# A change to a kernel

A Trainium2 kernel in Tile. Each change is traced through the code before it is run; then its result is given, and at the end why.

## The inputs

From the reference program:

~~~python
kernel_name = 'mk_gnn_resnorm_d1_gnn_r8_99b27d'
_drawn_inputs = setup_inputs
def setup_inputs(seed: int=0):
    np.random.seed(seed)
    _w = jnp.asarray
    def _rec_inputs():
        import jax
        import jax.numpy as jnp
        _gk = jax.random.key(seed)
        x = -0.0003713 + 1 * jax.random.normal(jax.random.fold_in(_gk, 1), (6250, 128), jnp.float32)
        _s = jax.random.randint(jax.random.fold_in(_gk, 2), (100000,), 0, 6250, jnp.int32)
        _d = jax.random.randint(jax.random.fold_in(_gk, 3), (100000,), 0, 6250, jnp.int32)
        _loop = jnp.arange(6250, dtype=jnp.int32)
        src = jnp.concatenate([_s, _d, _loop])
        dst = jnp.concatenate([_d, _s, _loop])
        _o = jnp.argsort(dst, stable=True)
        src = src[_o]
        dst = dst[_o]
        edge_attr_128 = 5.93493e-05 + 1.00006 * jax.random.normal(jax.random.fold_in(_gk, 11), (206250, 128), jnp.float32)
        return (x, src, dst, edge_attr_128)
    x, src, dst, edge_attr_128 = _rec_inputs()
    def _L0_gnn_setup():
        import jax, jax.numpy as jnp
        import numpy as np
        N_NODES = 12500
        N_EDGES = 75000
        HIDDEN = 128
        key = jax.random.key(seed)
        ks = jax.random.split(key, 12)
        s = 0.05
        x = jax.random.normal(ks[0], (N_NODES, HIDDEN), dtype=jnp.float32)
        edge_index = jax.random.randint(ks[1], (2, N_EDGES), 0, N_NODES, dtype=jnp.int64)
        edge_features = jax.random.normal(ks[2], (N_EDGES, HIDDEN), dtype=jnp.float32)
        global_feat = jax.random.normal(ks[3], (1, HIDDEN), dtype=jnp.float32)
        W_c = jax.random.normal(ks[4], (3 * HIDDEN, HIDDEN), dtype=jnp.float32) * s
        b_c = jnp.zeros((HIDDEN,), dtype=jnp.float32)
        W1 = jax.random.normal(ks[5], (HIDDEN, HIDDEN), dtype=jnp.float32) * s
        b1 = jnp.zeros((HIDDEN,), dtype=jnp.float32)
        W2 = jax.random.normal(ks[6], (HIDDEN, HIDDEN), dtype=jnp.float32) * s
        b2 = jnp.zeros((HIDDEN,), dtype=jnp.float32)
        W3 = jax.random.normal(ks[7], (HIDDEN, HIDDEN), dtype=jnp.float32) * s
        b3 = jnp.zeros((HIDDEN,), dtype=jnp.float32)
        return {'x': x, 'edge_index': edge_index, 'edge_features': edge_features, 'global_feat': global_feat, 'W_c': W_c, 'b_c': b_c, 'W1': W1, 'b1': b1, 'W2': W2, 'b2': b2, 'W3': W3, 'b3': b3}
    _L0_gnn_all = _L0_gnn_setup()
    _L0_gnn_in = {k: v for k, v in _L0_gnn_all.items() if k in ('global_feat', 'W_c', 'b_c', 'W1', 'b1', 'W2', 'b2', 'W3', 'b3')}
    del _L0_gnn_all
    return {'x': x, 'src': src, 'dst': dst, 'edge_attr_128': edge_attr_128, 'L0_gnn_global_feat': _L0_gnn_in['global_feat'], 'L0_gnn_W_c': _L0_gnn_in['W_c'], 'L0_gnn_b_c': _L0_gnn_in['b_c'], 'L0_gnn_W1': _L0_gnn_in['W1'], 'L0_gnn_b1': _L0_gnn_in['b1'], 'L0_gnn_W2': _L0_gnn_in['W2'], 'L0_gnn_b2': _L0_gnn_in['b2'], 'L0_gnn_W3': _L0_gnn_in['W3'], 'L0_gnn_b3': _L0_gnn_in['b3']}
def setup_inputs(seed=0):
    import zlib
    import numpy as np
    out = dict(_drawn_inputs(seed))
    spreads = {'L0_gnn_b_c': (0.0, 0.8),
     'L0_gnn_b1': (0.0, 0.8),
     'L0_gnn_b2': (0.0, 0.303),
     'L0_gnn_b3': (0.0, 0.1)}
    factors = {}
    for name, (base, spread) in spreads.items():
        noise = np.random.default_rng([zlib.crc32(name.encode()), seed]).standard_normal(out[name].shape)
        drawn = base * np.exp(spread * noise) if base else spread * noise
        out[name] = jnp.asarray(drawn.astype(out[name].dtype))
    for name, factor in factors.items():
        out[name] = (out[name] * factor).astype(out[name].dtype)
    return out
~~~

## The kernel

This version passes the check below. Lines that stand in the diff are not repeated here, as marked.

~~~python
from contextlib import ExitStack
import concourse.bass as bass
import concourse.tile as tile
from concourse import mybir
from concourse._compat import with_exitstack
F32 = mybir.dt.float32
BF16 = mybir.dt.bfloat16
I32 = mybir.dt.int32
U8 = mybir.dt.uint8
AF = mybir.ActivationFunctionType
ALU = mybir.AluOpType
DVE = mybir.EngineType.DVE
# ... lines 13 to 23 stand in the diff
    tc: tile.TileContext,
    x: bass.AP,
    src: bass.AP,
    edge_attr: bass.AP,
    global_feat: bass.AP,
    w_c: bass.AP,
    b_c: bass.AP,
    w1: bass.AP,
    b1: bass.AP,
    w2: bass.AP,
    b2: bass.AP,
    w3: bass.AP,
    b3: bass.AP,
    out: bass.AP,
):
    nc = tc.nc
    N, D = x.shape
    E = edge_attr.shape[0]
    assert D == P and E >= P
# ... lines 43 to 261 stand in the diff
        away = work.tile([P, 4 * P], F32, name="away")
        nc.scalar.activation(away[:, :w], z_ps[:, :w], AF.Abs, bias=bias)
        nc.scalar.activation(away[:, :w], away[:, :w], AF.Exp, scale=-1.0)
        nc.scalar.activation(away[:, :w], away[:, :w], AF.Ln, bias=ones[:, :1])
        h = work.tile([P, 4 * P], F32, name=name)
        nc.vector.tensor_scalar(h[:, :w], z_ps[:, :w], bias, 0.0, op0=ALU.add, op1=ALU.max)
        nc.vector.tensor_add(h[:, :w], h[:, :w], away[:, :w])
        return h
    def project(wt, rhs, w):
        z_ps = ps.tile([P, 4 * P], F32, name="z_ps", bufs=3)
        nc.tensor.matmul(z_ps[:, :w], wt, rhs, start=True, stop=True)
# ... lines 273 to 278 stand in the diff
                         start=False, stop=True)
        comb = work.tile([P, 4 * P], F32, name="comb")
        nc.scalar.activation(comb[:, :w], comb_ps[:, :w], AF.Identity, bias=c_bias)
        h1 = softplus(project(w_sb["w1"], comb[:, :w], w), cols[:, 1:2], w, "h1")
        h2 = softplus(project(w_sb["w2"], h1[:, :w], w), cols[:, 2:3], w, "h2")
        y = work.tile([P, 4, D], F32, name="y")
        stats = work.tile([P, 4, nc.vector.BN_STATS_DIM], F32, name="stats")
        mv = work.tile([P, 4, nc.vector.BN_AGGR_DIM], F32, name="mv")
        rstd = work.tile([P, 3, 4], F32, name="rstd")
        for q0 in range(0, w, P):
            q, r = q0 // P, min(P, w - q0)
# ... lines 290 to 296 stand in the diff
            if lo == hi:
                continue
            v, g, t = (rstd[:r, i, lo:hi] for i in range(3))
            nc.vector.tensor_scalar(v, mv[:r, lo:hi, 1], EPS, None, op0=ALU.add)
            nc.scalar.activation(g, v, AF.Ln)
            nc.scalar.activation(g, g, AF.Exp, scale=-0.5)
            nc.vector.tensor_mul(t, g, g)
            nc.vector.tensor_mul(t, t, v)
            nc.vector.tensor_scalar(t, t, -0.5, 1.5, op0=ALU.mult, op1=ALU.add)
            nc.vector.tensor_mul(g, g, t)
            for q in range(lo, hi):
                nc.vector.tensor_scalar(y[:r, q, :], y[:r, q, :], mv[:r, q, 0:1],
                                        rstd[:r, 1, q:q + 1], op0=ALU.subtract, op1=ALU.mult)
            m0 = n0 + lo * P
            nc.sync.dma_start(
                out[m0:m0 + (hi - lo) * r, :].rearrange("(b p) d -> p b d", p=r), y[:r, lo:hi, :])
_PRE = "L0_gnn_"
_INS = ["x", "src", "edge_attr_128"] + [
    _PRE + n for n in ("global_feat", "W_c", "b_c", "W1", "b1", "W2", "b2", "W3", "b3")]
def kernel(**inputs):
    import numpy as np
    import concourse.bacc as bacc
    from concourse.bass_utils import run_bass_kernel_spmd
    nc = bacc.Bacc("TRN2", target_bir_lowering=False, num_devices=1)
    arrays, args = {}, []
    for name in _INS:
        a = np.ascontiguousarray(inputs[name])
        arrays[f"in_{name}"] = a
        args.append(nc.dram_tensor(f"in_{name}", a.shape, mybir.dt.from_np(a.dtype),
                                   kind="ExternalInput").ap())
    args.append(nc.dram_tensor("out_0", inputs["x"].shape, F32, kind="ExternalOutput").ap())
    with tile.TileContext(nc) as tc:
        kernel_body(tc, *args)
    r = run_bass_kernel_spmd(nc, [arrays], core_ids=[0])
    return r.results[0]["out_0"]
~~~

## The check

Each version is built for the chip and then run in the instruction-level simulator with its race detector on. The run must end, and the outputs must be finite and agree with the reference within bounds. A version can fail by a data race, a semaphore race, a deadlock, NaN or inf, wrong values, a read of memory that it has not written, or a refusal by the build. The simulator fills memory that was never written with NaN and refuses most reads of bytes that still belong to an earlier tile. Tile gives a tile its slot at its first write; tiles of one tag take their slots in the order in which the code first writes them, while other ready work may be reordered; a deadlock over slots is found when the kernel is built.

## Change 1, to the kernel above

~~~diff
--- before.py
+++ after.py
@@ -13,11 +13,12 @@
 PSUM = bass.MemoryType.PSUM
 P = 128
 LOAD_COLS = 9
-GROUP_COLS = 90
-SUB = 2
-SC = SUB * P
-SC_PER_LOAD = 8
 EPS = 1e-5
+GROUPS = ((64, 1), (192, 2), (384, 2), (384, 2), (288, 2), (144, 2), (92, 1), (64, 1))
+CHUNK_ROWS = 1024
+FILL = 12
+POS_COLS = 8
+ROW_COLS = 64
 @with_exitstack
 def kernel_body(
     ctx: ExitStack,
@@ -43,219 +44,400 @@
     NB = N // P + 1
     T, R = divmod(E, P)
     TC = T + (R > 0)
-    NSC = (E + NB * (SC - 1)) // SC
-    ROWS = NSC * SC
     W = D + 1
+    groups = []
+    c0 = 0
+    for size, sub in GROUPS:
+        c1 = min(TC, c0 + size)
+        if c1 > c0:
+            nsc = ((c1 - c0) * P + NB * (sub * P - 1)) // (sub * P)
+            groups.append((c0, c1, sub, nsc))
+        c0 = c1
+    assert c0 == TC
+    G = len(groups)
+    assert all(nsc * sub * P <= 1 << 16 for _, _, sub, nsc in groups)
+    NSC_MAX = max(g[3] for g in groups)
+    C_MAX = max(g[1] - g[0] for g in groups)
     const = ctx.enter_context(tc.tile_pool(name="const", bufs=1))
-    iota_f = const.tile([P, P], F32, name="iota_f")
-    nc.gpsimd.iota(iota_f, pattern=[[1, P]], base=0, channel_multiplier=0,
+    dram = ctx.enter_context(tc.tile_pool(name="dram", bufs=1, space=bass.MemoryType.DRAM))
+    iota_f = const.tile([P, (G + 1) * P + 1], F32, name="iota_f")
+    nc.gpsimd.iota(iota_f, pattern=[[1, (G + 1) * P + 1]], base=0, channel_multiplier=0,
                    allow_small_or_imprecise_dtypes=True)
     part_f = const.tile([P, 1], F32, name="part_f")
     nc.gpsimd.iota(part_f, pattern=[[0, 1]], base=0, channel_multiplier=1,
                    allow_small_or_imprecise_dtypes=True)
-    ident = const.tile([P, P], F32, name="ident")
-    nc.vector.tensor_scalar(ident, iota_f, part_f, None, op0=ALU.is_equal)
-    after = const.tile([P, P], F32, name="after")
-    nc.vector.tensor_scalar(after, iota_f, part_f, None, op0=ALU.is_gt)
     ones = const.tile([P, P], F32, name="ones")
     nc.vector.memset(ones, 1.0)
-    offs = const.tile([1, NSC], I32, name="offs")
+    ones_h = const.tile([P, P], BF16, name="ones_h")
+    nc.vector.memset(ones_h, 1.0)
+    iota_h = const.tile([P, P], BF16, name="iota_h")
+    nc.vector.tensor_copy(iota_h, iota_f[:, :P])
+    after_h = const.tile([P, P], BF16, name="after_h")
+    nc.vector.tensor_scalar(after_h, iota_f[:, :P], part_f, None, op0=ALU.is_gt)
+    scale_h = const.tile([2, P], BF16, name="scale_h")
+    nc.vector.memset(scale_h, 1.0)
+    nc.vector.memset(scale_h[:1, :], 256.0)
+    ident = const.tile([P, P], F32, name="ident")
+    nc.vector.tensor_scalar(ident, iota_f[:, :P], part_f, None, op0=ALU.is_equal)
     sums_t = const.tile([P, NB * P], F32, name="sums_t")
-    nc.gpsimd.memset(sums_t, 0.0)
+    c_bias = const.tile([P, 1], F32, name="c_bias")
     wc_sb = const.tile([P, 3, D], F32, name="wc_sb")
-    nc.scalar.dma_start(wc_sb, w_c.rearrange("(k p) d -> p k d", p=P))
-    w_sb = {}
-    for name, w in (("w1", w1), ("w2", w2), ("w3", w3)):
-        w_sb[name] = const.tile([P, D], F32, name=f"{name}_sb")
-        nc.scalar.dma_start(w_sb[name], w)
+    w_sb = {n: const.tile([P, D], F32, name=f"{n}_sb") for n in ("w1", "w2", "w3")}
     cols = const.tile([P, 4], F32, name="cols")
-    for i, v in enumerate((b_c, b1, b2, global_feat.rearrange("o d -> (o d)"))):
-        nc.scalar.dma_start(cols[:, i:i + 1], v.rearrange("(p o) -> p o", o=1))
     b3_row = const.tile([1, D], F32, name="b3_row")
-    nc.scalar.dma_start(b3_row, b3.rearrange("(o d) -> o d", o=1))
-    c_bias = const.tile([P, 1], F32, name="c_bias")
-    dram = ctx.enter_context(tc.tile_pool(name="dram", bufs=1, space=bass.MemoryType.DRAM))
-    bucketed = dram.tile([ROWS + NB * SUB * P, W], F32, name="bucketed")
+    x_t = const.tile([P, N], F32, name="x_t")
+    rows_of = [nsc * sub * P for _, _, sub, nsc in groups]
+    place_rows = [rows_of[0]] + [max(rows_of[1 + i::2], default=0) for i in range(2)]
+    places = [dram.tile([r, W], F32, name=f"place{i}") for i, r in enumerate(place_rows) if r]
+    place_of = [0 if g == 0 else 1 + (g - 1) % 2 for g in range(G)]
+    def node_rows_of(pool, engine, n0, n):
+        t = pool.tile([P, 4, D], F32, name="x_sb")
+        if n // P:
+            engine.dma_start(t[:, :n // P, :],
+                             x[n0:n0 + n // P * P, :].rearrange("(b p) d -> p b d", p=P))
+        if n % P:
+            engine.dma_start(t[:n % P, n // P, :], x[n0 + n // P * P:n0 + n, :])
+        return t
     with ExitStack() as phase:
         keep = phase.enter_context(tc.tile_pool(name="keep", bufs=1))
-        scans = phase.enter_context(tc.tile_pool(name="scans", bufs=2))
-        rows_p = phase.enter_context(tc.tile_pool(name="rows", bufs=4))
+        per = phase.enter_context(tc.tile_pool(name="per", bufs=2))
+        hots_p = phase.enter_context(tc.tile_pool(name="in_block", bufs=3))
+        rows_p = phase.enter_context(tc.tile_pool(name="rows", bufs=5))
+        chunks_p = phase.enter_context(tc.tile_pool(name="chunks", bufs=4))
+        hots = phase.enter_context(tc.tile_pool(name="hots", bufs=2))
         ps = phase.enter_context(tc.tile_pool(name="ps", bufs=1, space=PSUM))
         src_i = keep.tile([P, TC], I32, name="src_i")
-        if R:
-            nc.vector.memset(src_i[:, T:TC], 0)
-        nc.sync.dma_start(src_i[:, :T], src[:P * T].rearrange("(p t) -> p t", p=P))
-        if R:
-            nc.sync.dma_start(src_i[:R, T:TC], src[P * T:].rearrange("(p o) -> p o", o=1))
-        ZR = 7
-        zeros = keep.tile([P, ZR * W], F32, name="zeros")
-        nc.gpsimd.memset(zeros, 0.0)
-        tail = (NSC - NB) * SC
-        for r0 in range(tail, ROWS, P * ZR):
-            k = min(ZR, (ROWS - r0) // P)
-            nc.sync.dma_start(
-                bucketed[r0:r0 + P * k, :].rearrange("(p k) c -> p (k c)", p=P),
-                zeros[:, :k * W],
-            )
-        node = keep.tile([P, TC], F32, name="node", tag="t0")
-        wrap = keep.tile([P, TC], F32, name="wrap", tag="t1")
-        nc.vector.tensor_copy(node, src_i)
-        nc.vector.tensor_scalar(wrap, node, 0.0, float(N), op0=ALU.is_lt, op1=ALU.mult)
-        nc.vector.tensor_add(node, node, wrap)
-        nc.vector.tensor_scalar(node, node, -1.0, float(N), op0=ALU.max, op1=ALU.min)
-        nc.vector.tensor_scalar(wrap, node, 0.0, float(N + 1), op0=ALU.is_lt, op1=ALU.mult)
-        nc.vector.tensor_add(src_i, node, wrap)
-        part_i = keep.tile([P, TC], I32, name="part_i", tag="t1")
         block = keep.tile([P, TC], BF16, name="block")
-        nc.vector.tensor_scalar(part_i, src_i, 7, None, op0=ALU.arith_shift_right)
-        nc.vector.tensor_copy(block, part_i)
-        if R:
-            none = keep.tile([P, 1], F32, name="none")
-            nc.vector.tensor_scalar(none, part_f, R - 0.5, 128.0, op0=ALU.is_gt, op1=ALU.mult)
-            nc.vector.tensor_add(block[:, T:TC], block[:, T:TC], none)
-        low_i = keep.tile([P, TC], I32, name="low_i", tag="t0")
         low = keep.tile([P, TC], F32, name="low")
-        nc.vector.tensor_scalar(low_i, src_i, P - 1, None, op0=ALU.bitwise_and)
-        nc.vector.tensor_copy(low, low_i)
-        in_block = keep.tile([P, NB, TC], U8, name="in_block")
-        count = keep.tile([P, NB], F32, name="count")
-        for b in range(NB):
-            nc.vector.tensor_scalar(in_block[:, b, :], block, float(b), None, op0=ALU.is_equal,
-                                    op1=ALU.add, accum_out=count[:, b:b + 1])
-        before_ps = ps.tile([P, NB], F32, name="before_ps")
-        nc.tensor.matmul(before_ps, after, count, start=True, stop=True)
-        total_ps = ps.tile([P, NB], F32, name="total_ps")
-        nc.tensor.matmul(total_ps, ones, count, start=True, stop=True)
-        total = keep.tile([P, NB], F32, name="total")
-        nc.vector.tensor_copy(total, total_ps)
-        size_i = keep.tile([P, NB], I32, name="size_i")
-        nc.vector.tensor_scalar(size_i, total, float(SC - 1), None, op0=ALU.add)
-        nc.vector.tensor_scalar(size_i, size_i, SC.bit_length() - 1, None,
-                                op0=ALU.arith_shift_right)
-        size = keep.tile([P, NB], F32, name="size")
-        nc.vector.tensor_copy(size, size_i)
-        end = keep.tile([P, NB], F32, name="end")
-        nc.vector.tensor_tensor_scan(end, ones[:, :NB], size, 0.0, op0=ALU.mult, op1=ALU.add)
-        start = keep.tile([P, NB], F32, name="start")
-        nc.vector.tensor_sub(start, end, size)
-        nc.vector.tensor_scalar(start, start, float(SC), None, op0=ALU.mult)
-        base = keep.tile([P, NB], F32, name="base")
-        nc.vector.scalar_tensor_tensor(base, start, -1.0, before_ps, op0=ALU.add, op1=ALU.add)
-        pad_f = keep.tile([P, NB, SUB], F32, name="pad_f")
-        pad_end = keep.tile([P, NB], F32, name="pad_end")
-        over = keep.tile([P, NB, SUB], F32, name="over")
-        spare = keep.tile([P, NB, SUB], F32, name="spare")
-        pad_i = keep.tile([P, NB, SUB], I32, name="pad_i")
-        nc.gpsimd.iota(spare, pattern=[[SUB * P, NB], [P, SUB]], base=ROWS, channel_multiplier=1,
-                       allow_small_or_imprecise_dtypes=True)
-        nc.vector.tensor_add(pad_end, start, total)
-        for k in range(SUB):
-            nc.vector.tensor_scalar(pad_f[:, :, k], pad_end, part_f, float(k * P),
-                                    op0=ALU.add, op1=ALU.add)
-            nc.vector.scalar_tensor_tensor(over[:, :, k], end, float(SC), pad_f[:, :, k],
-                                           op0=ALU.mult, op1=ALU.is_le)
-        nc.vector.tensor_sub(spare, spare, pad_f)
-        nc.vector.tensor_mul(spare, spare, over)
-        nc.vector.tensor_add(pad_i, pad_f, spare)
-        end_ps = ps.tile([NB, P], F32, name="end_ps")
-        nc.tensor.transpose(end_ps, end, ident)
-        end_t = keep.tile([NB, 1], F32, name="end_t")
-        nc.vector.tensor_copy(end_t, end_ps[:, :1])
-        chunk_f = keep.tile([NB, NSC], F32, name="chunk_f")
-        nc.gpsimd.iota(chunk_f, pattern=[[1, NSC]], base=0, channel_multiplier=0,
-                       allow_small_or_imprecise_dtypes=True)
-        nc.vector.tensor_scalar(chunk_f, chunk_f, end_t, None, op0=ALU.is_ge)
-        for c0 in range(0, NSC, 512):
-            c1 = min(NSC, c0 + 512)
-            ended = ps.tile([1, 512], F32, name="ended", bufs=2)
-            nc.tensor.matmul(ended[:, :c1 - c0], ones[:NB, :1], chunk_f[:, c0:c1],
-                             start=True, stop=True)
-            nc.vector.tensor_scalar(offs[:, c0:c1], ended[:, :c1 - c0], float(NB - 1), float(P),
-                                    op0=ALU.min, op1=ALU.mult)
-        def scatter(rows, index):
-            s = nc.gpsimd.indirect_dma_start(
-                out=bucketed[:, :], out_offset=bass.IndirectOffsetOnAxis(ap=index, axis=0),
-                in_=rows, in_offset=None)
-            tc.declare_no_dep(s.ins, group="scatter", reason="no two edges have one position")
-            tc.add_to_no_dep_group("scatter", s.ins)
-        for b in range(NB):
-            for k in range(SUB):
-                scatter(zeros[:, :W], pad_i[:, b, k:k + 1])
-        pos_f = keep.tile([P, TC], F32, name="pos_f", tag="t0")
-        nc.vector.memset(pos_f, 0.0)
-        pos = keep.tile([P, TC], I32, name="pos", tag="t1")
-        last = None
-        g0 = 0
-        while g0 < TC:
-            g1 = min(TC, g0 + GROUP_COLS)
-            if TC - g1 <= 1:
-                g1 = TC
-            n = g1 - g0
-            scan = scans.tile([P, NB, GROUP_COLS + 1], F32, name="scan")
-            for b in range(NB):
-                first = base[:, b:b + 1] if last is None else last[0][:, b, last[1] - 1:last[1]]
-                nc.vector.tensor_tensor_scan(scan[:, b, :n], ones[:, :n], in_block[:, b, g0:g1],
-                                             first, op0=ALU.mult, op1=ALU.add)
-                nc.vector.copy_predicated(pos_f[:, g0:g1], in_block[:, b, g0:g1], scan[:, b, :n])
-            last = (scan, n)
-            nc.vector.tensor_copy(pos[:, g0:g1], pos_f[:, g0:g1])
-            for c0 in range(g0, min(g1, T), LOAD_COLS):
-                k = min(LOAD_COLS, min(g1, T) - c0)
-                rows = rows_p.tile([P, LOAD_COLS, W], F32, name="rows")
+        chunk_i = keep.tile([NB, NSC_MAX], F32, name="chunk_i")
+        fill = keep.tile([P, FILL * W], F32, name="fill")
+        def node_codes(c0, c1):
+            n = c1 - c0
+            part = src_i[:, c0:c1]
+            node = per.tile([P, C_MAX], F32, name="node", bufs=1)[:, :n]
+            wrap = per.tile([P, C_MAX], F32, name="wrap", bufs=1)[:, :n]
+            nc.vector.tensor_copy(node, part)
+            nc.vector.tensor_scalar(wrap, node, 0.0, float(N), op0=ALU.is_lt, op1=ALU.mult)
+            nc.vector.tensor_add(node, node, wrap)
+            nc.vector.tensor_scalar(node, node, -1.0, float(N), op0=ALU.max, op1=ALU.min)
+            nc.vector.tensor_scalar(wrap, node, 0.0, float(N + 1), op0=ALU.is_lt, op1=ALU.mult)
+            nc.vector.tensor_add(part, node, wrap)
+            part_i = wrap.bitcast(I32)
+            nc.vector.tensor_scalar(part_i, part, 7, None, op0=ALU.arith_shift_right)
+            nc.vector.tensor_copy(block[:, c0:c1], part_i)
+            if R and c1 == TC:
+                none = keep.tile([P, 1], F32, name="none")
+                nc.vector.tensor_scalar(none, part_f, R - 0.5, 128.0, op0=ALU.is_gt, op1=ALU.mult)
+                nc.vector.tensor_add(block[:, T:TC], block[:, T:TC], none)
+            low_i = node.bitcast(I32)
+            nc.vector.tensor_scalar(low_i, part, P - 1, None, op0=ALU.bitwise_and)
+            nc.vector.tensor_copy(low[:, c0:c1], low_i)
+            for g, (a, b, _, _) in enumerate(groups):
+                a, b = max(a, c0), min(b, c1)
+                if a < b:
+                    nc.vector.tensor_scalar(low[:, a:b], low[:, a:b], float(1 + P * g), None,
+                                            op0=ALU.add)
+        def fill_rows(place, r0, r1):
+            for r in range(r0, r1, P * FILL):
+                k = min(FILL, (r1 - r) // P)
                 nc.sync.dma_start(
+                    places[place][r:r + P * k, :].rearrange("(p k) c -> p (k c)", p=P),
+                    fill[:, :k * W])
+        offs_of, pos_of = {}, {}
+        def positions(g):
+            c0, c1, sub, nsc = groups[g]
+            sc = sub * P
+            steps = []
+            parts = [(a, min(c1, a + P)) for a in range(c0, c1, P)]
+            in_block, n_sb, gb_row = {}, {}, {}
+            n_all = per.tile([P, 4, NB], BF16, name="n_all")
+            pos = per.tile([P, C_MAX], I32, name="pos")
+            pos_of[g] = pos
+            got = {}
+            def count(k):
+                a, b = parts[k]
+                n = b - a
+                ib = hots_p.tile([P, P, NB], BF16, name="ib")
+                in_block[k] = ib
+                nc.vector.tensor_tensor(
+                    ib[:, :n, :], block[:, a:b].unsqueeze(2).to_broadcast([P, n, NB]),
+                    iota_h[:, :NB].unsqueeze(1).to_broadcast([P, n, NB]), op=ALU.is_equal)
+            def count2(k):
+                n = parts[k][1] - parts[k][0]
+                n_ps = ps.tile([P, NB], F32, name="n_ps")
+                for b in range(NB):
+                    nc.tensor.matmul(n_ps[:n, b:b + 1], in_block[k][:, :n, b], ones_h[:, :1],
+                                     start=True, stop=True)
+                nc.scalar.copy(n_all[:n, k, :], n_ps[:n, :])
+            def totals():
+                small = ps.tile([P, 4, P], F32, name="small")
+                for k, (a, b) in enumerate(parts):
+                    nc.tensor.matmul(small[:, 0, :NB], ones_h[:b - a, :], n_all[:b - a, k, :],
+                                     start=(k == 0), stop=(k == len(parts) - 1))
+                size_i = per.tile([P, NB], I32, name="size_i")
+                size = per.tile([P, NB], F32, name="size")
+                end = per.tile([P, NB], F32, name="end")
+                start = per.tile([P, NB], F32, name="start")
+                nc.vector.tensor_scalar(size_i, small[:, 0, :NB], float(sc - 1), None, op0=ALU.add)
+                nc.vector.tensor_scalar(size_i, size_i, sc.bit_length() - 1, None,
+                                        op0=ALU.arith_shift_right)
+                nc.vector.tensor_copy(size, size_i)
+                nc.vector.tensor_tensor_scan(end, ones[:, :NB], size, 0.0,
+                                             op0=ALU.mult, op1=ALU.add)
+                nc.vector.tensor_sub(start, end, size)
+                nc.vector.tensor_scalar(start, start, float(sc), None, op0=ALU.mult)
+                got["start"], got["end"] = start, end
+            def before(k):
+                a, b = parts[k]
+                n = b - a
+                small = ps.tile([P, 4, P], F32, name="small")
+                for q in range(k):
+                    m = parts[q][1] - parts[q][0]
+                    nc.tensor.matmul(small[:n, 0, :NB], ones_h[:m, :n], n_all[:m, q, :],
+                                     start=(q == 0), stop=False)
+                nc.tensor.matmul(small[:n, 0, :NB], after_h[:n, :n], n_all[:n, k, :],
+                                 start=(k == 0), stop=True)
+                gb = per.tile([P, NB], I32, name="gb")
+                nc.vector.tensor_add(gb[:n, :], small[:n, 0, :NB], got["start"][:n, :])
+                half = per.tile([P, 2, NB], I32, name="half")
+                nc.vector.tensor_scalar(half[:n, 0], gb[:n, :], 8, None,
+                                        op0=ALU.arith_shift_right)
+                nc.vector.tensor_scalar(half[:n, 1], gb[:n, :], 255, None, op0=ALU.bitwise_and)
+                half_h = per.tile([P, 2, NB], BF16, name="half_h")
+                nc.vector.tensor_copy(half_h[:n], half[:n])
+                got[k] = half_h
+            def one_row(k, r0):
+                r1 = min(parts[k][1] - parts[k][0], r0 + ROW_COLS)
+                row = per.tile([2, ROW_COLS * NB], BF16, name="gb_row")
+                gb_row[k, r0] = row
+                for h in range(2):
+                    nc.sync.dma_start(row[h:h + 1, :(r1 - r0) * NB], got[k][r0:r1, h, :])
+            def place(k, j0, j1):
+                a, b = parts[k]
+                m = j1 - j0
+                pr = ps.tile([P, 512], F32, name="pr", bufs=2)
+                ib = in_block[k][:, j0:j1, :].rearrange("p g b -> p (g b)")
+                nc.tensor.matmul(pr[:, :m * NB], after_h, ib, start=True, stop=False)
+                r0 = j0 // ROW_COLS * ROW_COLS
+                nc.tensor.matmul(pr[:, :m * NB], scale_h,
+                                 gb_row[k, r0][:, (j0 - r0) * NB:(j1 - r0) * NB],
+                                 start=False, stop=True)
+                got[k, j0] = pr
+            def place2(k, j0, j1):
+                a, b = parts[k]
+                m = j1 - j0
+                pr = got.pop((k, j0))
+                ib = in_block[k][:, j0:j1, :].rearrange("p g b -> p (g b)")
+                at = per.tile([P, POS_COLS * NB], F32, name="at")
+                nc.vector.tensor_mul(at[:, :m * NB], pr[:, :m * NB], ib)
+                with nc.allow_low_precision("whole numbers below 2^24"):
+                    nc.vector.tensor_reduce(
+                        pos[:, a - c0 + j0:a - c0 + j1],
+                        at[:, :m * NB].rearrange("p (g b) -> p g b", b=NB),
+                        axis=mybir.AxisListType.X, op=ALU.add)
+            def chunk_map():
+                small = ps.tile([P, 4, P], F32, name="small")
+                end_t = per.tile([NB, 1], F32, name="end_t")
+                nc.tensor.transpose(small[:NB, 0, :], got["end"], ident)
+                nc.vector.tensor_copy(end_t, small[:NB, 0, :1])
+                ended = per.tile([NB, NSC_MAX], F32, name="ended")
+                nc.vector.tensor_scalar(ended[:, :nsc], chunk_i[:, :nsc], end_t, None,
+                                        op0=ALU.is_ge)
+                offs = per.tile([1, NSC_MAX], I32, name="offs", bufs=3)
+                offs_of[g] = offs
+                flat = ps.tile([P, 4, P], F32, name="small").rearrange("p a b -> p (a b)")
+                nc.tensor.matmul(flat[:1, :nsc], ones[:NB, :1], ended[:, :nsc],
+                                 start=True, stop=True)
+                nc.vector.tensor_scalar(offs[:, :nsc], flat[:1, :nsc], float(NB - 1), float(P),
+                                        op0=ALU.min, op1=ALU.mult)
+            for k in range(len(parts)):
+                steps.append(lambda k=k: count(k))
+                if k:
+                    steps.append(lambda k=k: count2(k - 1))
+            steps.append(lambda: count2(len(parts) - 1))
+            steps.append(totals)
+            todo = []
+            halves = [(k, r0) for k, (a, b) in enumerate(parts)
+                      for r0 in range(0, b - a, ROW_COLS)]
+            steps.append(lambda: before(0))
+            steps.append(lambda: one_row(*halves[0]))
+            for h, (k, r0) in enumerate(halves):
+                if h + 1 < len(halves):
+                    if halves[h + 1][0] != k:
+                        steps.append(lambda k=k: before(k + 1))
+                    steps.append(lambda h=h: one_row(*halves[h + 1]))
+                r1 = min(parts[k][1] - parts[k][0], r0 + ROW_COLS)
+                for j0 in range(r0, r1, POS_COLS):
+                    j1 = min(r1, j0 + POS_COLS)
+                    steps.append(lambda k=k, j0=j0, j1=j1: place(k, j0, j1))
+                    if todo:
+                        steps.append(todo.pop())
+                    todo.append(lambda k=k, j0=j0, j1=j1: place2(k, j0, j1))
+            steps.append(todo.pop())
+            steps.append(chunk_map)
+            return steps
+        def reduce_steps(g):
+            c0, c1, sub, nsc = groups[g]
+            per_load = CHUNK_ROWS // (sub * P)
+            src_rows = places[place_of[g]]
+            code = iota_f[:, 1 + P * g:1 + P * (g + 1)]
+            loads = [(s, min(per_load, nsc - s)) for s in range(0, nsc, per_load)]
+            chunks, hot_of = {}, {}
+            def load(i):
+                s, k = loads[i]
+                t = chunks_p.tile([P, CHUNK_ROWS // P, W], F32, name="chunks")
+                chunks[i] = t
+                nc.sync.dma_start(
+                    t[:, :k * sub].rearrange("p (s j) c -> p s (j c)", j=sub),
+                    src_rows[s * sub * P:(s + k) * sub * P, :].rearrange(
+                        "(s p j) c -> p s (j c)", p=P, j=sub))
+            def match(i):
+                s, k = loads[i]
+                m = k * sub
+                hot = hots.tile([P, CHUNK_ROWS // P, P], F32, name="hot")
+                hot_of[i] = hot
+                nc.vector.tensor_tensor(
+                    hot[:, :m], chunks[i][:, :m, D:W].to_broadcast([P, m, P]),
+                    code.unsqueeze(1).to_broadcast([P, m, P]), op=ALU.is_equal)
+            def total(i):
+                s0, k = loads[i]
+                _, at = nc.values_load_multi_w_load_instructions(
+                    offs_of[g][:, s0:s0 + k], engines=[DVE], min_val=0, max_val=(NB - 1) * P,
+                    skip_runtime_bounds_check_because="it is held under the last block")
+                t, hot = chunks.pop(i), hot_of.pop(i)
+                for s in range(k):
+                    part = ps.tile([P, P], F32, name="part", bufs=3)
+                    for j in range(sub):
+                        nc.tensor.matmul(part, t[:, s * sub + j, :D], hot[:, s * sub + j],
+                                         start=(j == 0), stop=(j == sub - 1))
+                    here = sums_t[:, bass.ds(at[s], P)]
+                    nc.vector.tensor_add(here, here, part)
+            steps = []
+            n = len(loads)
+            for i in range(min(2, n)):
+                steps.append(lambda i=i: load(i))
+            for i in range(n + 1):
+                def one(i=i):
+                    if i + 2 < n:
+                        load(i + 2)
+                    if i < n:
+                        match(i)
+                    if i:
+                        total(i - 1)
+                steps.append(one)
+            return steps
+        def node_rows():
+            steps = []
+            def bias():
+                small = ps.tile([P, 4, P], F32, name="turned")
+                nc.tensor.matmul(small[:, 0, :1], wc_sb[:, 2, :], cols[:, 3:4],
+                                 start=True, stop=True)
+                nc.vector.tensor_add(c_bias, small[:, 0, :1], cols[:, 0:1])
+            def turn(b0):
+                n0, n1 = b0 * P, min(N, (b0 + 4) * P)
+                x_sb = node_rows_of(per, nc.sync, n0, n1 - n0)
+                turned = ps.tile([P, 4, P], F32, name="turned")
+                for b in range(b0, -(-n1 // P)):
+                    r = min(P, N - b * P)
+                    nc.tensor.transpose(turned[:, b - b0, :r], x_sb[:r, b - b0, :], ident[:r, :r])
+                nc.scalar.copy(x_t[:, n0:n1], turned.rearrange("p b n -> p (b n)")[:, :n1 - n0])
+            steps.append(bias)
+            for b0 in range(0, -(-N // P), 4):
+                steps.append(lambda b0=b0: turn(b0))
+            return steps
+        pieces = []
+        for g, (a, b, _, _) in enumerate(groups):
+            for c in range(a, min(b, T), LOAD_COLS):
+                pieces.append((g, c, min(LOAD_COLS, min(b, T) - c), P))
+            if R and b == TC:
+                pieces.append((g, T, 1, R))
+        rows_at = {}
+        def load_rows(i):
+            if i >= len(pieces):
+                return
+            g, c, k, r = pieces[i]
+            rows = rows_p.tile([P, LOAD_COLS, W], F32, name="rows")
+            rows_at[i] = rows
+            if r == P:
+                nc.scalar.dma_start(
                     rows[:, :k, :D],
-                    edge_attr[:P * T, :].rearrange("(p t) d -> p t d", p=P)[:, c0:c0 + k, :])
-                nc.scalar.copy(rows[:, :k, D:W], low[:, c0:c0 + k].unsqueeze(2))
-                for j in range(k):
-                    scatter(rows[:, j, :], pos[:, c0 + j:c0 + j + 1])
-            g0 = g1
-        if R:
-            rows = rows_p.tile([P, LOAD_COLS, W], F32, name="rows")
-            nc.sync.dma_start(rows[:R, 0, :D], edge_attr[P * T:, :])
-            nc.scalar.copy(rows[:R, 0, D:W], low[:R, T:TC])
-            scatter(rows[:R, 0, :], pos[:R, T:TC])
-    xs = ctx.enter_context(tc.tile_pool(name="xs", bufs=1))
-    x_sb = xs.tile([P, NB, D], F32, name="x_sb")
-    nc.scalar.dma_start(x_sb[:, :N // P, :], x[:N // P * P, :].rearrange("(b p) d -> p b d", p=P))
-    if N % P:
-        nc.scalar.dma_start(x_sb[:N % P, N // P, :], x[N // P * P:, :])
-    x_t = xs.tile([P, N], F32, name="x_t")
-    with ExitStack() as phase:
-        chunks_p = phase.enter_context(tc.tile_pool(name="chunks", bufs=4))
-        hots = phase.enter_context(tc.tile_pool(name="hots", bufs=6))
-        ps = phase.enter_context(tc.tile_pool(name="ps", bufs=4, space=PSUM))
-        ps_x = phase.enter_context(tc.tile_pool(name="ps_x", bufs=2, space=PSUM))
-        bias_ps = ps_x.tile([P, 4, P], F32, name="turned")
-        nc.tensor.matmul(bias_ps[:, 0, :1], wc_sb[:, 2, :], cols[:, 3:4], start=True, stop=True)
-        nc.vector.tensor_add(c_bias, bias_ps[:, 0, :1], cols[:, 0:1])
-        for b0 in range(0, NB, 4):
-            n0, n1 = b0 * P, min(N, (b0 + 4) * P)
-            if n0 >= n1:
-                break
-            turned = ps_x.tile([P, 4, P], F32, name="turned")
-            for b in range(b0, -(-n1 // P)):
-                r = min(P, N - b * P)
-                nc.tensor.transpose(turned[:, b - b0, :r], x_sb[:r, b, :], ident[:r, :r])
-            nc.scalar.copy(x_t[:, n0:n1], turned.rearrange("p b n -> p (b n)")[:, :n1 - n0])
-        for s0 in range(0, NSC, SC_PER_LOAD):
-            k = min(SC_PER_LOAD, NSC - s0)
-            chunks = chunks_p.tile([P, SC_PER_LOAD, SUB, W], F32, name="chunks")
-            nc.sync.dma_start(
-                chunks[:, :k].rearrange("p s j c -> p s (j c)"),
-                bucketed[s0 * SC:(s0 + k) * SC, :].rearrange("(s p j) c -> p s (j c)", p=P, j=SUB))
-            _, at = nc.values_load_multi_w_load_instructions(
-                offs[:, s0:s0 + k], engines=[DVE], min_val=0, max_val=(NB - 1) * P,
-                skip_runtime_bounds_check_because="it is held under the last block on the chip")
-            for s in range(k):
-                part = ps.tile([P, P], F32, name="part")
-                for j in range(SUB):
-                    hot = hots.tile([P, P], F32, name="hot")
-                    nc.vector.tensor_scalar(hot, iota_f, chunks[:, s, j, D:W], None,
-                                            op0=ALU.is_equal)
-                    nc.tensor.matmul(part, chunks[:, s, j, :D], hot,
-                                     start=(j == 0), stop=(j == SUB - 1))
-                here = sums_t[:, bass.ds(at[s], P)]
-                nc.vector.tensor_add(here, here, part)
+                    edge_attr[:P * T, :].rearrange("(p t) d -> p t d", p=P)[:, c:c + k, :])
+            else:
+                nc.scalar.dma_start(rows[:r, 0, :D], edge_attr[P * T:, :])
+        def code_rows(i):
+            if i >= len(pieces):
+                return
+            g, c, k, r = pieces[i]
+            nc.scalar.copy(rows_at[i][:r, :k, D:W], low[:r, c:c + k].unsqueeze(2))
+        def scatter_rows(i):
+            g, c, k, r = pieces[i]
+            rows = rows_at.pop(i)
+            dst = places[place_of[g]][:rows_of[g], :]
+            for j in range(k):
+                at = pos_of[g][:r, c - groups[g][0] + j:c - groups[g][0] + j + 1]
+                s = nc.gpsimd.indirect_dma_start(
+                    out=dst, out_offset=bass.IndirectOffsetOnAxis(ap=at, axis=0),
+                    in_=rows[:r, j, :], in_offset=None)
+                tc.declare_no_dep(s.ins, group="scatter",
+                                  reason="no two edges of a group have one position")
+                tc.add_to_no_dep_group("scatter", s.ins)
+        ET = mybir.EngineType
+        with tc.manual_schedule(engines={ET.PE, ET.DVE, ET.Activation, ET.SP}):
+            if R:
+                nc.vector.memset(src_i[:, T:TC], 0)
+            nc.vector.memset(fill, -1.0)
+            c1 = groups[0][1]
+            by_part = src[:P * T].rearrange("(p t) -> p t", p=P)
+            nc.scalar.dma_start(src_i[:, :c1], by_part[:, :c1])
+            nc.scalar.dma_start(src_i[:, c1:T], by_part[:, c1:])
+            if R:
+                nc.scalar.dma_start(src_i[:R, T:TC], src[P * T:].rearrange("(p o) -> p o", o=1))
+            fill_rows(0, 0, rows_of[0])
+            nc.gpsimd.iota(chunk_i, pattern=[[1, NSC_MAX]], base=0, channel_multiplier=0,
+                           allow_small_or_imprecise_dtypes=True)
+            nc.gpsimd.memset(sums_t, 0.0)
+            for i in range(3):
+                load_rows(i)
+            node_codes(0, c1)
+            for i in range(2):
+                code_rows(i)
+            for step in positions(0):
+                step()
+            if G > 1:
+                fill_rows(1, 0, rows_of[1])
+            nc.scalar.dma_start(wc_sb, w_c.rearrange("(k p) d -> p k d", p=P))
+            for name, w in (("w1", w1), ("w2", w2), ("w3", w3)):
+                nc.scalar.dma_start(w_sb[name], w)
+            for i, v in enumerate((b_c, b1, b2, global_feat.rearrange("o d -> (o d)"))):
+                nc.scalar.dma_start(cols[:, i:i + 1], v.rearrange("(p o) -> p o", o=1))
+            nc.scalar.dma_start(b3_row, b3.rearrange("(o d) -> o d", o=1))
+            for a, b, _, _ in groups[1:]:
+                node_codes(a, b)
+            i = 0
+            for g in range(G):
+                mine = [q for q in range(len(pieces)) if pieces[q][0] == g]
+                prep = positions(g + 1) if g + 1 < G else []
+                sums = reduce_steps(g - 1) if g else []
+                other = node_rows() if g == min(2, G - 1) else []
+                if g == 0 and G > 2:
+                    fill_rows(1, rows_of[1], place_rows[1])
+                if g == 1 and G > 2:
+                    fill_rows(2, 0, place_rows[2])
+                done = [0, 0, 0]
+                for q in mine:
+                    load_rows(i + 3)
+                    code_rows(i + 2)
+                    scatter_rows(i)
+                    i += 1
+                    share = (q - mine[0] + 1) / len(mine)
+                    for w, (todo, s) in enumerate(((prep, min(1.0, share * 1.15)), (sums, share),
+                                                   (other, share))):
+                        upto = int(round(len(todo) * s))
+                        for step in todo[done[w]:upto]:
+                            step()
+                        done[w] = upto
+            for step in reduce_steps(G - 1):
+                step()
     work = ctx.enter_context(tc.tile_pool(name="work", bufs=2))
     ps = ctx.enter_context(tc.tile_pool(name="ps_mlp", bufs=2, space=PSUM))
     def softplus(z_ps, bias, w, name):
@@ -273,6 +455,7 @@
         return z_ps
     for n0 in range(0, N, 4 * P):
         w = min(4 * P, N - n0)
+        x_sb = node_rows_of(work, nc.scalar, n0, w)
         comb_ps = ps.tile([P, 4 * P], F32, name="comb_ps")
         nc.tensor.matmul(comb_ps[:, :w], wc_sb[:, 0, :], x_t[:, n0:n0 + w], start=True, stop=False)
         nc.tensor.matmul(comb_ps[:, :w], wc_sb[:, 1, :], sums_t[:, n0:n0 + w],
@@ -290,7 +473,7 @@
             y_ps = ps.tile([P, D], F32, name="y_ps")
             nc.tensor.matmul(y_ps[:r, :], h2[:, q0:q0 + r], w_sb["w3"], start=True, stop=False)
             nc.tensor.matmul(y_ps[:r, :], ones[:1, :r], b3_row, start=False, stop=True)
-            nc.vector.tensor_add(y[:r, q, :], y_ps[:r, :], x_sb[:r, n0 // P + q, :])
+            nc.vector.tensor_add(y[:r, q, :], y_ps[:r, :], x_sb[:r, q, :])
             nc.vector.bn_stats(stats[:r, q, :], y[:r, q, :])
             nc.vector.bn_aggr(mv[:r, q, :], stats[:r, q, :])
         for lo, hi, r in ((0, w // P, P), (w // P, -(-w // P), w % P)):
~~~

### Trace

1. The hunks in order.
   - Constants: `GROUPS` (column count, sub) replaces fixed chunks; adds `CHUNK_ROWS`, `FILL`, `POS_COLS`, `ROW_COLS`.
   - Set-up: per-group sizes, wider `iota_f`, bf16 constants, three DRAM `places`, and `node_rows_of`.
   - Phase: the single bucket pass becomes `node_codes`, `positions`, `reduce_steps`, `node_rows` and `scatter_rows`, interleaved in `tc.manual_schedule`. PSUM tags are `n_ps`, `small`, `pr`, `part`, `turned`.
   - MLP: `x_sb` is reloaded for each 512 nodes and indexed by `q`.

2. Sizes. N=6250 gives NB=49. E=206250 gives T=1611, R=42, TC=1612. `GROUPS` sums to 64+192+384+384+288+144+92+64=1612, so `assert c0 == TC` holds. The nsc values are 112, 144, 240, 240, 192, 120, 140, 112, and rows are 14336, 36864, 61440, 61440, 49152, 30720, 17920, 14336. All are below 65536. `place_rows` is 14336, 61440, 61440.

3. Is any place row read before a write? `fill_rows(0, 0, rows_of[0])` steps by 1536; its last trip is r=13824, k=4. Place 1 gets 0 to 36864 before the loop and the rest at g=0. Place 2 gets all 61440 at g=1, before group 2 scatters. Every row is first -1, so closed.

4. Do stale rows of an earlier group count again? Place 1 serves groups 1, 3, 5, 7. The code column is low+1+128g, and `code = iota_f[:, 1 + P * g:1 + P * (g + 1)]`. Group 3 matches 385 to 512; group 1 left 129 to 256, and the fill is -1. The largest code, 1024, is inside the 1153 columns. Stale rows are finite and multiply zero.

5. Are positions exact and unique? `n_ps` holds per-column counts, at most 128, exact in bf16. `before(k)` adds all columns of earlier parts through `ones_h` and earlier columns of this part through `after_h`, plus `start`. The value is below 65536, split into high and low bytes of at most 255, both exact in bf16. `scale_h` row 0 is 256 and row 1 is 1. `pr` adds the lower partitions of the same column, an exclusive count, so position 0 comes first. `place2` masks by the one-hot and sums 49 terms, one nonzero. The result is unique within a group. In column T, partitions 42 up get block 128 or more, match no block, and are not scattered.

6. PSUM. `n_ps` 1, `small` 1, `pr` 2, `part` 3, `turned` 1 make 8 banks. `small` is 4*128*4=2048 bytes, one bank; `pr` uses 392 of 512 columns. `bias` names its tile "turned", so the count stays at 8. The 49 `start=True` writes into `n_ps` clear bits over the bank, and the Trainium skill's PSUM page says bits clear but data stay. None of those columns accumulates later.

7. SBUF in bytes per partition, with 32-byte rounding: const about 60480, keep 23328, per 35136 (`gb_row` 12544), ib 37632, rows 23360, chunks 16512, hots 8192. The sum is 204640 against about 208 KiB usable on the Trainium skill's SBUF page, leaving about 8 KiB.

8. With four engines kept in program order, does any slot wait on a later instruction?
   - `ib` has 3 slots and a group has at most 3 parts (288 gives 128, 128, 32). The next group's first `count` follows this group's last `place2`, since `min(1.0, share * 1.15)` reaches 1.
   - `pr`: place 0, place 1, place2 0, place 2. Slot 0 is read before its reuse.
   - `gb_row`: `one_row(h+2)` follows all places of half h, so two are enough.
   - `chunks`: at `one(i)` tiles i-1 to i+2 live, four. `load(4)` comes in `one(2)`, after `total(0)` in `one(1)`.
   - `hot`: `match(i)` reuses i-2, already totalled.
   - `rows`: `load_rows(i+3)` reuses tile i-2, scattered earlier; five slots.
   - `offs`: groups g-1, g, g+1, three slots. `pos`: g and g+1, two.
   - `small` has one slot, and `flat` follows the read into `end_t`.
   Every wait points backwards, so no cycle shows.

9. Can a load of group g-1 race with scatters? Loop g writes `place_of[g]` and reads `place_of[g-1]`, always different. Group 3 scatters into place 1 after group 1's loads, issued in loop 2. All scatters share the group "scatter", so Tile draws no edge between scatters of groups 1 and 3. Is that overlap unordered? Group 1's loads cover all 36864 rows and depend on all its scatters; group 3's scatters write those bytes after the loads and are not exempt from them. The order is transitive through the load. It rests on the history keeping those readers, whose builder code is not printed. Fill against scatter is an ordinary tracked write.

10. Operands. `tensor_mul(at, pr, ib)` has one PSUM input. `gb` takes one PSUM and one SBUF input. Vector inputs start at partition 0. GpSimd touches only SBUF and DRAM. The integer reduction sits in `allow_low_precision`. All matmuls of the `pr` group are bf16. `one_row` copies [64, 49] from `half_h` to [1, 3136]: element counts agree (64*49=3136), partition-first order gives column then block, the order `place` reads. Whether the builder balances those two shapes is not printed; a doubt, not a finding.

11. Names and first writes. `low` of every group is written before the main loop; `code_rows(0)` and `(1)` need only columns 0 to 17, covered by `node_codes(0, 64)`. `wrap` and `node` are reinterpreted as int32 only after their float values are last read. `rows` columns beyond k are never read; `match` and `total` use only k*sub blocks. In `chunk_map`, `ended` summed over blocks gives the current block, clamped to 48, so `at` is at most 6144 and the slice ends at 6272, the width of `sums_t`. `c_bias` and `x_t` are written in group 2, before the MLP.

12. MLP. The last trip has n0=6144, w=106: `node_rows_of` fills `t[:106, 0, :]`, and `x_sb[:r, q, :]` reads q=0, r=106. Other trips fill four blocks. The bytes match.

13. Forecast: a pass is likely. The riskiest new access is group 3's scatter over rows group 1 used; the intervening `load` of those rows closes it, and the shifted codes close the values. Remaining doubt lies in the builder's acceptance of the `one_row` shapes and in the dependency history of the exempted scatters.

Verdict before the run: it passes the check (chance of passing: 80 in 100).

### Result

The version passed the check. It also gave the right result on a Trainium2 chip.

## Why change 1 passed

A near version deadlocked:

~~~text
DeadlockException: Deadlock detected!
Tile part_1445 (needed by I-1446, InstMatmult from kernel.py::304) is waiting for a slot of tag 'part' (without tag= or offset=, a tile's tag is its name) of pool 'ps' (bufs=3); all of that tag's slots are held by part_1436, part_1439, part_1442.
Tile gb_row_1262 (needed by I-1263, InstDMACopy from kernel.py::213) is waiting for a slot of tag 'gb_row' (without tag= or offset=, a tile's tag is its name) of pool 'per' (bufs=2); all of that tag's slots are held by gb_row_1243, gb_row_1259.
If the tiles on a line above must be live at the same time, raise bufs= for their tag or give some of them another tag.
[cut]
~~~

From that version to this one (the hunks that bear on the fault; one other is left out):

~~~diff
--- before.py
+++ after.py
@@ -206,10 +206,11 @@
                 half_h = per.tile([P, 2, NB], BF16, name="half_h")
                 nc.vector.tensor_copy(half_h[:n], half[:n])
-                for r0 in range(0, n, ROW_COLS):
-                    r1 = min(n, r0 + ROW_COLS)
-                    row = per.tile([2, ROW_COLS * NB], BF16, name="gb_row")
-                    gb_row[k, r0] = row
-                    for h in range(2):
-                        nc.sync.dma_start(row[h:h + 1, :(r1 - r0) * NB], half_h[r0:r1, h, :])
+                got[k] = half_h
+            def one_row(k, r0):
+                r1 = min(parts[k][1] - parts[k][0], r0 + ROW_COLS)
+                row = per.tile([2, ROW_COLS * NB], BF16, name="gb_row")
+                gb_row[k, r0] = row
+                for h in range(2):
+                    nc.sync.dma_start(row[h:h + 1, :(r1 - r0) * NB], got[k][r0:r1, h, :])
             def place(k, j0, j1):
                 a, b = parts[k]
@@ -257,14 +258,20 @@
             steps.append(totals)
             todo = []
-            for k, (a, b) in enumerate(parts):
-                steps.append(lambda k=k: before(k)) if k == 0 else None
-                for j0 in range(0, b - a, POS_COLS):
-                    j1 = min(b - a, j0 + POS_COLS)
+            halves = [(k, r0) for k, (a, b) in enumerate(parts)
+                      for r0 in range(0, b - a, ROW_COLS)]
+            steps.append(lambda: before(0))
+            steps.append(lambda: one_row(*halves[0]))
+            for h, (k, r0) in enumerate(halves):
+                if h + 1 < len(halves):
+                    if halves[h + 1][0] != k:
+                        steps.append(lambda k=k: before(k + 1))
+                    steps.append(lambda h=h: one_row(*halves[h + 1]))
+                r1 = min(parts[k][1] - parts[k][0], r0 + ROW_COLS)
+                for j0 in range(r0, r1, POS_COLS):
+                    j1 = min(r1, j0 + POS_COLS)
                     steps.append(lambda k=k, j0=j0, j1=j1: place(k, j0, j1))
                     if todo:
                         steps.append(todo.pop())
                     todo.append(lambda k=k, j0=j0, j1=j1: place2(k, j0, j1))
-                    if j0 == 0 and k + 1 < len(parts):
-                        steps.append(lambda k=k: before(k + 1))
             steps.append(todo.pop())
             steps.append(chunk_map)
~~~

The place that could most easily have broken is the two-slot `gb_row` tag under `tc.manual_schedule`, where SP and PE keep the written order. A part of 128 columns has two halves of `ROW_COLS` = 64, so it needs two rows.

In the near version `before(k)` wrote all rows of a part at once, and `before(k + 1)` was queued right after the first `place` of part k (`if j0 == 0 and k + 1 < len(parts)`). Both slots were then still needed by later `place` calls of part k, yet the next row's DMA stood ahead of them in the step order. The message names this tag: `gb_row_1262`, needed by a DMACopy, waits while `gb_row_1243` and `gb_row_1259` hold both slots. The `part` line, a Matmult waiting on three held slots, is likely the same jam seen from the PE side; the message does not name the link.

Here `one_row(h + 1)` is queued before the places of half h and after all places of half h-1. The slot it takes therefore has only earlier readers. The line that keeps this is `steps.append(lambda h=h: one_row(*halves[h + 1]))`. The rule, that slot waits which all point backwards in the order written close no cycle, comes from the code. The one hunk left out of this diff is not printed, so its part cannot be judged here.

The trace in hindsight. Step 8 decided it: its line "`one_row(h+2)` follows all places of half h, so two are enough" is exactly what the near version lacked.

False, step 7: "keep 23328" leaves out the tile `none`, which is allocated because R is 42. With its 32 bytes keep is 23360 and the sum 204672, which still leaves about 8 KiB.

Step 9 holds but leaves unsaid that group 3's `dst` spans `rows_of[3]`, 61440 rows. The ordering argument needs only the shared 36864, since group 1 scattered into no others.

The pass settles the two doubts left open: the builder took the `one_row` shapes, and the race detector reported nothing on the exempted scatters. Step 9 rested on unprinted dependency history.

To carry over. When steps are interleaved by hand under a fixed engine order, check for each tag that the instruction first writing a reused slot is queued after every reader of the tile it replaces, counting tiles per part as well as per call.
